# A change to a kernel

A Trainium2 kernel in Tile. Each change is traced through the code before it is run; then its result is given, and at the end why.

## The kernel

This version passes the check below. Parts that the changes do not touch are left out, as marked.

~~~python
from contextlib import ExitStack
import concourse.bass as bass
import concourse.tile as tile
from concourse import mybir
from concourse._compat import with_exitstack
from concourse.expressions import smin
from concourse.masks import make_identity
F32 = mybir.dt.float32
I32 = mybir.dt.int32
U32 = mybir.dt.uint32
AF = mybir.ActivationFunctionType
ALU = mybir.AluOpType
# ... lines 13 to 19 stand in the diff
EXTRA = SLOTS - FIRST
QUAD = 4
ZERO = 1024
NG = EXTRA // QUAD
XT = 6
LEAD = 4
# ... lines 26 to 28 left out
def after(tc, ins, others, kind, why):
    dep = mybir.DependencyInfo(kind, mybir.DependencyReason.DATA)
    for o in others:
        tc.add_manual_dep(ins.ins, o.ins.name, dep, reason=why)
class Scatters:
    def __init__(self, tc, key):
        self.tc, self.key, self.all, self.ended = tc, key, [], None
    def add(self, ins):
        tc = self.tc
        keep = [o.ins for o in self.all[:1]]
        tc.declare_no_dep(ins.ins, group=self.key, keep=keep, reason="distinct rows")
        tc.add_to_no_dep_group(self.key, ins.ins)
        if self.all:
            after(tc, ins, self.all[:1], mybir.DependencyClass.NoSync, "behind the first scatter")
        self.all.append(ins)
# ... lines 44 to 73 left out
):
    nc = tc.nc
    B, N, D = x.shape
    NT = N // P
    DH = D // P
    HN = 512
    NV = N // HN
    HT = HN // P
    const = ctx.enter_context(tc.tile_pool(name="const", bufs=1))
    dram = ctx.enter_context(tc.tile_pool(name="dram", bufs=1, space=bass.MemoryType.DRAM))
    small = ctx.enter_context(tc.tile_pool(name="small", bufs=4))
    psum = []
    def bank():
        return psum[-1].tile([P, HN], F32, tag="bank", name="bank")
    def psum_pool(stack, name, bufs):
        psum.append(stack.enter_context(tc.tile_pool(name=name, bufs=bufs, space=bass.MemoryType.PSUM)))
        return psum[-1]
    recent = []
# ... lines 92 to 103 left out
    adj_sb = const.tile([P, NT, N], F32, name="adj_sb")
    adj_v = adj.rearrange("(t p) v -> p t v", p=P)
    def load_first_weights(pool, queue):
        w = pool.tile([P, DH, 3, D], F32, name="w1")
# ... lines 108 to 110 left out
        wm = pool.tile([P, DH, D], F32, name="wm")
# ... lines 112 to 114 left out
    ident = const.tile([P, P], F32, name="ident")
    make_identity(nc, ident)
    def column(a, name):
        t = const.tile([P, DH], F32, name=name)
        nc.sync.dma_start(t, a.rearrange("(h p) -> p h", p=P))
        return t
    def everywhere(a, n, name):
        t = const.tile([P, n], F32, name=name)
        nc.sync.dma_start(t, bcast_rows(a, n))
        return t
    beta2 = everywhere(g0_beta2, 1, "beta2")
    beta3 = everywhere(g0_beta3, 1, "beta3")
    b1r = everywhere(g0_b1, D, "b1r")
    def transpose_weight(dst, src):
        ps = bank()
        for dh in range(DH):
            for eh in range(DH):
# ... lines 132 to 159 stand in the diff
    hT_d = dram.tile([GB, P, DH * N], F32, name="hT_d")
    NGR = B // GB
    u_d = [dram.tile([N, GB * D], F32, name=f"u{g}_d") for g in range(NGR)]
    v_d = [dram.tile([N, GB * D], F32, name=f"v{g}_d") for g in range(NGR)]
    DUMP = N * N
    SPARE = DUMP + XT * QUAD * P
    dense = [dram.tile([SPARE + N * SLOTS, GB], F32, name=f"dense{i}_d") for i in range(BUFS)]
    TABLE = NG * NT * P
    WORDS = 16
    extra_d = dram.tile([2 * TABLE, WORDS], F32, name="extra_d")
    slot_v = const.tile([P, NT, SLOTS], U32, name="slot_v")
    slot_a = const.tile([P, NT, SLOTS], F32, name="slot_a")
    slot_at = const.tile([P, NT, SLOTS], U32, name="slot_at")
    x_node = const.tile([P, XT, 1 + QUAD], U32, name="x_node")
    x_at = const.tile([P, XT, QUAD], U32, name="x_at")
    x_a = const.tile([P, XT, QUAD], F32, name="x_a")
# ... lines 176 to 184 stand in the diff
    def load_kept(pools, b):
        h = load_h(pools[0], b)
        hT = node_pairs(pools[0].tile([P, DH * N], F32, tag="wide", name="hT"))
        nc.sync.dma_start(hT.rearrange("p h n -> p (h n)"), hT_d[b])
        return h, hT
    def turned(pool, h):
        hT = node_pairs(pool.tile([P, DH * N], F32, tag="wide", name="hT"))
        for v in range(NV):
            for dh in range(DH):
                ps = bank()
                for c in range(HT):
                    t = v * HT + c
# ... lines 197 to 205 stand in the diff
        yield 2.4
        for t0 in range(0, NT, 2):
            st = st_pool.tile([P, 2, 3, D], F32, tag="st", name="st")
            for c in range(2):
                t = t0 + c
                ps, ps2 = bank(), bank()
                for dh in range(DH):
                    product(
                        ps, hT[:, dh, t * P : (t + 1) * P], w1[:, dh, :2, :].rearrange("p s k -> p (s k)"),
                        start=dh == 0, stop=dh == DH - 1,
                    )
                for dh in range(DH):
                    product(
                        ps2[:, :D], hT[:, dh, t * P : (t + 1) * P], w1[:, dh, 2, :],
                        start=dh == 0, stop=dh == DH - 1,
                    )
                nc.vector.tensor_tensor(st[:, c, 0, :], ps[:, :D], b1r, ALU.add)
                nc.scalar.activation(st[:, c, 1, :], ps[:, D:], AF.Copy)
                nc.scalar.activation(st[:, c, 2, :], ps2[:, :D], AF.Copy)
                yield 2.6
            ts = slice(t0, t0 + 2)
            for side, d in ((0, u_d[g]), (1, v_d[g])):
                view = d.rearrange("(t p) (c k) -> p t c k", p=P, c=GB)
# ... lines 229 to 235 stand in the diff
                cols = slice(v * HN, (v + 1) * HN)
                ps = bank()
                for ut in range(NT):
                    product(
                        ps, h[:, ut, dh * P : (dh + 1) * P], adj_sb[:, ut, cols],
                        start=ut == 0, stop=ut == NT - 1,
                    )
                nc.vector.tensor_tensor(mT[:, dh, cols], ps, hT[:, dh, cols], ALU.mult)
                yield 6.9
        zb = node_pairs(pools[1].tile([P, DH * N], F32, tag="wide", name="zb"))
        for v in range(NV):
            cols = slice(v * HN, (v + 1) * HN)
            for eh in range(DH):
                ps = bank()
                for dh in range(DH):
                    product(
                        ps, wm[:, dh, eh * P : (eh + 1) * P], mT[:, dh, cols], start=dh == 0, stop=dh == DH - 1,
                    )
                nc.vector.scalar_tensor_tensor(zb[:, eh, cols], hT[:, eh, cols], beta1, ps, ALU.mult, ALU.add)
            yield 3.4
        nc.sync.dma_start(zb_d[b], zb.rearrange("p h n -> p (h n)"))
    NF = NG * NT
    to_u = const.tile([P, NF], U32, name="to_u")
# ... lines 259 to 274 stand in the diff
        nc.gpsimd.memset(ones, 1.0)
        below = prep1.tile([P, P], F32, name="below")
        nc.gpsimd.affine_select(
            out=below, in_=ones, pattern=[[1, P]], compare_op=ALU.is_gt, fill=0.0, base=0, channel_multiplier=-1,
        )
        spare_row = prep1.tile([P, NF], F32, name="spare_row")
        nc.gpsimd.iota(
            spare_row, pattern=[[P, NF]], base=TABLE, channel_multiplier=1, allow_small_or_imprecise_dtypes=True
# ... lines 283 to 285 left out
        nc.gpsimd.iota(
            empty[:, :, 1 + 2 * QUAD : 1 + 3 * QUAD], pattern=[[QUAD * P, XT], [P, QUAD]], base=DUMP,
            channel_multiplier=1, allow_small_or_imprecise_dtypes=True,
        )
        nc.sync.dma_start(extra_d[: XT * P].rearrange("(i p) w -> p i w", p=P), empty)
        w2r = everywhere(g0_W2.rearrange("d o -> (d o)"), D, "w2r")
        b1c = column(g0_b1, "b1c")
        w2c = column(g0_W2.rearrange("d o -> (d o)"), "w2c")
        bac = column(g0_ba, "bac")
        bmc = column(g0_bm, "bmc")
        l1b = column(g1_b, "l1b")
        b2s = everywhere(g0_b2, 1, "b2s")
        beta1 = everywhere(g0_beta1, 1, "beta1")
# ... lines 299 to 326 stand in the diff
            left = prep.tile([P, N], F32, tag="left", name="left")
            nc.vector.tensor_scalar(left, row, 0.0, 0.0, ALU.not_equal, ALU.add, accum_out=there[:, t : t + 1])
            src = row
            for r in range(SLOTS // 8):
                s = slice(8 * r, 8 * r + 8)
                nc.vector.max(out=slot_a[:, t, s], in_=src)
                if r < SLOTS // 8 - 1:
                    nc.vector.match_replace(
# ... lines 335 to 341 stand in the diff
        full = prep1.tile([P, NG, NT], F32, name="full")
        for q in range(NG):
            nc.vector.tensor_scalar(full[:, q, :], slot_a[:, :, FIRST + QUAD * q], 0.0, None, ALU.is_gt)
        flags = full.rearrange("p g t -> p (g t)")
        ps = bank()
        nc.tensor.matmul(ps[:, :NF], below, flags, start=True, stop=True)
        ps2 = bank()
        nc.tensor.matmul(ps2[:, :NF], ones, flags, start=True, stop=True)
        held = prep1.tile([P, NT, SLOTS], F32, name="held")
        nc.vector.tensor_scalar(held, slot_a, 0.0, None, ALU.is_gt)
        counts = prep1.tile([P, 4], F32, name="counts")
        nc.vector.tensor_reduce(counts[:, 0:1], held, AX.XY, ALU.add)
        nc.vector.tensor_reduce(counts[:, 1:2], there, AX.X, ALU.add)
# ... lines 355 to 369 left out
        while step < NF:
            nxt = prep1.tile([P, NF], F32, name=f"run{step}")
            nc.vector.tensor_copy(nxt[:, :step], run[:, :step])
            nc.vector.tensor_tensor(nxt[:, step:], run[:, step:], run[:, : NF - step], ALU.add)
# ... lines 374 to 376 left out
        nc.vector.tensor_scalar(fits, run[:, NF - 1 : NF], float(XT * P), None, ALU.is_le)
        ok = const.tile([P, 1], I32, name="ok")
        nc.vector.scalar_tensor_tensor(ok, ps3[:, :1], 0.0, fits, ALU.is_equal, ALU.mult)
        to = prep1.tile([P, NF], F32, name="to")
        nc.vector.tensor_tensor(to, run, total, ALU.subtract)
        nc.vector.tensor_tensor(to, to, ps[:, :NF], ALU.add)
        nc.vector.tensor_tensor(to, to, spare_row, ALU.subtract)
        nc.vector.tensor_tensor(to, to, flags, ALU.mult)
        nc.vector.tensor_tensor(to_u, to, spare_row, ALU.add)
        more(1000)
# ... lines 387 to 395 stand in the diff
    def layers(pools, b, edge_sums, h, hT, w1, wm):
        wide, row, part = pools
        def wtile(name):
            return wide.tile([P, DH * N], F32, tag="wide", name=name)
        def feat_major(name):
            return wtile(name).rearrange("p (h n) -> p h n", h=DH)
        def node_major(name):
            return wtile(name).rearrange("p (t d) -> p t d", t=NT)
        mT = feat_major("mT")
        for dh in range(DH):
            for v in range(NV):
                cols = slice(v * HN, (v + 1) * HN)
                ps = bank()
# ... lines 409 to 415 left out
        for dh in range(DH):
# ... lines 417 to 420 left out
        for v in range(NV):
            cols = slice(v * HN, (v + 1) * HN)
# ... lines 423 to 433 left out
        for jt in range(NT):
# ... lines 435 to 444 left out
        for v in range(NV):
            cols = slice(v * HN, (v + 1) * HN)
            sums = [bank() for _ in range(DH)]
            for jt in range(NT):
                a = part.tile([P, HN], F32, tag="part", name="adjT_in")
                nc.sync.dma_start(a, adjT_d[jt][:, cols])
                for eh in range(DH):
                    nc.tensor.matmul(
                        sums[eh], y[:, jt, eh * P : (eh + 1) * P], a, start=jt == 0, stop=jt == NT - 1,
                    )
                if jt % 4 == 3:
                    yield
            for eh in range(DH):
                nc.scalar.activation(x1T[:, eh, cols], sums[eh], AF.Relu, bias=l1b[:, eh : eh + 1])
# ... lines 459 to 465 stand in the diff
                for dh in range(DH):
                    nc.tensor.matmul(
                        ps, rows[:, dh, :], xT[:, dh, v * HN : (v + 1) * HN],
                        start=dh == 0, stop=dh == DH - 1,
                    )
                nc.vector.tensor_scalar(frow[:, v * HN : (v + 1) * HN], ps, b2, None, ALU.add)
            fcol = small.tile([P, NT], F32, name="fcol")
            feats = node_major("feats")
            for jt in range(NT):
                ps = bank()
                for dh in range(DH):
                    nc.tensor.matmul(
                        ps[:, : D + 1], xT[:, dh, jt * P : (jt + 1) * P], wT[:, dh, :],
# ... lines 479 to 485 left out
            for v in range(NV):
                cols = slice(v * HN, (v + 1) * HN)
                eT = [wtile("eT").rearrange("p (t n) -> p t n", n=HN) for _ in range(2)]
                total = small.tile([P, HT], F32, name="total")
                for c in range(HT):
                    it = v * HT + c
# ... lines 492 to 533 left out
        def store(v, o):
            back = wtile("back").rearrange("p (t d) -> p t d", d=D)
            for c in range(HT):
                it = v * HT + c
# ... lines 538 to 545 left out
    with tc.If(listed > 0) as arm:
        with ExitStack() as stack:
            zs = stack.enter_context(tc.tile_pool(name="zs", bufs=2))
            slot_pool = stack.enter_context(tc.tile_pool(name="slots", bufs=LEAD + 2))
            wide_z = stack.enter_context(tc.tile_pool(name="wide_z", bufs=4))
            wide_t = stack.enter_context(tc.tile_pool(name="wide_t", bufs=5))
            acc_psum = stack.enter_context(tc.tile_pool(name="acc", bufs=4, space=bass.MemoryType.PSUM))
            psum_pool(stack, "banks", 4)
            gd_pool = stack.enter_context(tc.tile_pool(name="gd", bufs=4))
            gc_pool = stack.enter_context(tc.tile_pool(name="gc", bufs=2))
            put = [Scatters(tc, f"scores {g}") for g in range(NGR)]
            finished = []
            TW = NT * (D + 1)
            def acc_bank():
                return acc_psum.tile([P, HN], F32, tag="acc", name="acc")
# ... lines 561 to 564 left out
            def scatter(dst, at, src):
                return nc.gpsimd.indirect_dma_start(
                    out=dst[:], out_offset=bass.IndirectOffsetOnAxis(ap=at, axis=0), in_=src, in_offset=None,
                )
            def score_steps(pool):
                W = GB * D
                todo = [
                    (g, t, k) for g in range(NGR) for t in range(NT + XT) for k in range(FIRST if t < NT else QUAD)
# ... lines 573 to 578 stand in the diff
                )
                spare = pool.tile([P, NT, SLOTS], F32, name="spare")
                nc.gpsimd.iota(
                    spare, pattern=[[P * SLOTS, NT], [1, SLOTS]], base=SPARE, channel_multiplier=SLOTS,
                    allow_small_or_imprecise_dtypes=True,
                )
                held = pool.tile([P, NT, SLOTS], F32, name="held")
                where = pool.tile([P, NT, SLOTS], F32, name="where")
                for part in (slice(0, FIRST), slice(FIRST, SLOTS)):
                    for t in range(NT):
                        for lo in range(part.start, part.stop, 8):
                            sl = slice(lo, lo + 8)
                            nc.vector.max_index(slot_v[:, t, sl], slot_a[:, t, sl], adj_sb[:, t, :])
# ... lines 592 to 602 left out
                    nc.vector.tensor_tensor(slot_at[:, :, part], at, spare[:, :, part], ALU.add)
                    yield
                def to_extra_rows():
                    rows = pool.tile([P, NG, NT, WORDS], F32, name="xrows")
                    nc.gpsimd.memset(rows, 0.0)
                    for q in range(NG):
                        sl = slice(FIRST + QUAD * q, FIRST + QUAD * (q + 1))
                        nc.vector.tensor_copy(rows[:, q, :, 0], node)
                        nc.vector.tensor_copy(rows[:, q, :, 1 : 1 + QUAD], slot_v[:, :, sl])
                        nc.vector.tensor_copy(rows[:, q, :, 1 + QUAD : 1 + 2 * QUAD], slot_a[:, :, sl])
                        nc.vector.tensor_copy(rows[:, q, :, 1 + 2 * QUAD : 1 + 3 * QUAD], slot_at[:, :, sl])
                    moved = Scatters(tc, "extra rows")
# ... lines 615 to 629 stand in the diff
                    for _ in range(2 if len(waiting) > 4 else 1):
# ... lines 631 to 636 stand in the diff
                        ss[t] = small.tile([P, FIRST, GB], F32, tag="s", name="s")
                    s = ss[t]
                    add = nc.vector.tensor_tensor(z, z, u, ALU.add)
                    after(tc, add, recent[:1], mybir.DependencyClass.Sync, "keeps pace")
                    zk = z.rearrange("p (c k) -> p c k", k=D)
                    nc.vector.scalar_tensor_tensor(
                        zk, zk, 0.0, w2r[:, None, :].to_broadcast([P, GB, D]), ALU.max, ALU.mult
                    )
                    for c in range(GB):
                        nc.scalar.activation(zk[:, c, :], zk[:, c, :], AF.Copy, accum_out=s[:, k, c : c + 1])
                    if n == 8:
                        moved = to_extra_rows()
                    if k == slots - 1:
                        sv = s[:, :slots, :].rearrange("p s c -> p (s c)")
                        nc.scalar.activation(sv, sv, AF.Exp, bias=nb2, scale=-1.0)
                        nc.vector.tensor_scalar(sv, sv, 1.0, None, ALU.add)
                        nc.vector.reciprocal(sv, sv)
                        gt = small.tile([P, FIRST, GB], F32, tag="g", name="gt")
                        nc.vector.tensor_tensor(
                            gt[:, :slots, :], s[:, :slots, :],
                            av[:, :slots].unsqueeze(2).to_broadcast([P, slots, GB]), ALU.mult,
                        )
                        for j in range(slots):
                            waiting.append((put[g], dense[g % BUFS], at[:, j : j + 1], gt[:, j, :]))
                        if t == NT + XT - 1:
                            for group, *what in waiting:
# ... lines 663 to 671 stand in the diff
                    return FIRST, slot_v[:, t, :], slot_at[:, t, :], slot_a[:, t, :]
                return QUAD, x_node[:, t - NT, 1:], x_at[:, t - NT, :], x_a[:, t - NT, :]
            def fetch(us, zt, g, t, k):
                if k == 0:
                    u = us[g, t] = zs.tile([P, GB * D], F32, tag="u", name="u")
                    if t < NT:
                        nc.sync.dma_start(u, u_d[g][t * P : (t + 1) * P, :])
                    else:
                        gather(u, u_d[g], x_node[:, t - NT, 0:1])
                z = zt[g, t, k] = slot_pool.tile([P, GB * D], F32, tag="z", name="z")
                gather(z, v_d[g], lists(t)[1][:, k : k + 1])
            class Side:
                def __init__(self, steps):
                    self.steps, self.owed = steps, 0.0
                def along(self, main, rate):
                    for us in main:
                        self.owed += us * rate
# ... lines 689 to 694 stand in the diff
                side = Side(score_steps(own1))
# ... lines 696 to 737 stand in the diff
                    tops = small.tile([P, NV], F32, tag="tops", name="tops")
                    sh = small.tile([P, 4], F32, tag="shift", name="shift")
                    banks = []
                    for v in range(NV):
                        ps = bank()
                        for dh in range(DH):
                            product(
                                ps, rows[:, dh, :], xs[i][:, dh, v * HN : (v + 1) * HN],
# ... lines 746 to 748 left out
                        banks.append(ps)
# ... lines 750 to 752 left out
                    nc.vector.scalar_tensor_tensor(sh[:, 3:4], b2, 2.0, sh[:, 0:1], ALU.mult, ALU.add)
                    for v in range(NV):
                        nc.vector.tensor_scalar(
                            r[:, v * HN : (v + 1) * HN], banks[v], sh[:, 3:4], 0.0, ALU.add, ALU.max
                        )
                    nc.scalar.activation(r, r, AF.Exp, scale=-0.99)
                    rho.append(r)
                    shift.append(sh)
                    yield 3.4
                for i in range(2):
# ... lines 763 to 769 stand in the diff
                                start=dh == 0, stop=dh == DH - 1,
                            )
                        q = f[:, jt, D : D + 1]
                        nc.scalar.activation(q, ps[:, D : D + 1], AF.Exp, bias=shift[i][:, 1:2], scale=0.01)
                        nc.scalar.activation(
                            ta[:, jt : jt + 1], ps[:, D : D + 1], AF.Exp, bias=shift[i][:, 2:3], scale=0.99
                        )
                        if jt % 2:
                            nc.scalar.activation(f[:, jt, :D], ps[:, :D], AF.Identity, scale=q)
                        else:
                            nc.vector.tensor_scalar(f[:, jt, :D], ps[:, :D], q, None, ALU.mult)
                        yield 0.86
                    feats.append(f)
                    tau.append(ta)
                for i in range(2):
                    for v in range(NV):
# ... lines 786 to 792 stand in the diff
                            for c in range(HT):
                                product(
                                    acc[c][:, : D + 1], m[:, c * P : (c + 1) * P], feats[i][:, jt, :],
                                    start=jt == 0, stop=jt == NT - 1,
                                )
                            yield 1.7
                        share = small.tile([P, HT], F32, tag="share", name="share")
                        for c in range(HT):
                            nc.vector.reciprocal(share[:, c : c + 1], acc[c][:, D : D + 1])
                        finish(i, v, acc, share)
                        yield 1.2
            def with_edges(g, hw, z):
                view = dense[g % BUFS][:DUMP].rearrange("(t p v) b -> t p v b", p=P, v=N)
                QN = HN // 2
                for v in range(N // QN):
                    cols = slice(v * QN, (v + 1) * QN)
                    acc = [[acc_bank(), bank()] for _ in range(GB)]
                    for ut in range(NT):
                        gd = gd_pool.tile([P, QN, GB], F32, tag="gd", name="gd")
                        put[g].before(nc.sync.dma_start(gd, view[ut][:, cols, :]))
                        gc = gc_pool.tile([P, GB, QN], F32, tag="gc", name="gc")
# ... lines 814 to 827 left out
            def pair_layers(b, z, ahead):
                y = [node_major("y") for _ in range(2)]
                for jt in range(0, NT, 2):
                    for i in range(2):
# ... lines 832 to 838 left out
                        evacuate(y[i][:, jt : jt + 2, :], ps.rearrange("p (t d) -> p t d", t=2))
                        yield 1.7
                for v in range(NV):
                    cols = slice(v * HN, (v + 1) * HN)
                    acc = [[acc_bank() for _ in range(DH)] for _ in range(2)]
                    for jt in range(NT):
                        a = three.tile([P, HN], F32, tag="a", name="adjT_in")
                        nc.sync.dma_start(a, adjT_d[jt][:, cols])
                        for i in range(2):
                            for eh in range(DH):
                                product(
                                    acc[i][eh], y[i][:, jt, eh * P : (eh + 1) * P], a,
                                    start=jt == 0, stop=jt == NT - 1,
                                )
# ... lines 853 to 872 stand in the diff
                biased = [False, False]
                def third(i, v, acc, share):
                    if not biased[i]:
# ... lines 876 to 882 stand in the diff
                        it = v * HT + c
                        for k in range(2):
                            for dh in range(DH):
                                nc.tensor.transpose(
# ... lines 887 to 907 stand in the diff
                    next(side.steps)
                side.along(with_edges(g, hw, z), RATE[1])
                side.along(pair_layers(g * GB, z[:2], lambda: None), RATE[1])
                side.along(pair_layers(g * GB + 2, z[2:], lambda: ahead(g + 1)), RATE[1])
            assert next(side.steps, "end") == "end"
            psum.pop()
    with arm.Else():
        with ExitStack() as stack:
            wide = stack.enter_context(tc.tile_pool(name="dwide", bufs=9))
            row = stack.enter_context(tc.tile_pool(name="drow", bufs=6))
            hid_pool = stack.enter_context(tc.tile_pool(name="dhid", bufs=8))
            part = stack.enter_context(tc.tile_pool(name="dpart", bufs=4))
            own = stack.enter_context(tc.tile_pool(name="dstrip", bufs=1))
# ... lines 921 to 926 stand in the diff
            nc.vector.memset(strip, 0.0)
            for kh in range(DH):
                nc.vector.tensor_copy(strip[:, kh, Q - 1 : Q], w2c[:, kh : kh + 1])
            def every_pair(hT):
                preU = wide.tile([P, DH * N], F32, tag="wide", name="preU").rearrange("p (h n) -> p h n", h=DH)
                preV = wide.tile([P, DH * N], F32, tag="wide", name="preV").rearrange("p (h n) -> p h n", h=DH)
                for kh in range(DH):
                    for v in range(NV):
                        cols = slice(v * HN, (v + 1) * HN)
                        for side, dst in ((0, preU), (1, preV)):
                            ps = bank()
                            for dh in range(DH):
                                nc.tensor.matmul(
                                    ps, w1[:, dh, side, kh * P : (kh + 1) * P], hT[:, dh, cols],
# ... lines 941 to 990 left out
            with tc.For_i(0, B, 1) as b:
                h = load_h(wide, b)
                hT = turned(wide, h)
# ... lines 994 to 1004 left out
def kernel(**inputs):
# ... lines 1006 to 1012 left out
    for name in _INS:
        a = _np.ascontiguousarray(inputs[name])
        arrays[f"in_{name}_dram"] = a
        args.append(nc.dram_tensor(f"in_{name}_dram", a.shape, _mybir.dt.from_np(a.dtype), kind="ExternalInput").ap())
    shape = tuple(_np.shape(inputs["x"]))
    args.append(nc.dram_tensor("out_0_dram", shape, F32, kind="ExternalOutput").ap())
# ... lines 1019 to 1022 left out
~~~

## The check

Each version is built for the chip and then run in the instruction-level simulator with its race detector on. The run must end, and the outputs must be finite and agree with the reference within bounds. A version can fail by a data race, a semaphore race, a deadlock, NaN or inf, wrong values, a read of memory that it has not written, or a refusal by the build. The simulator fills memory that was never written with NaN and refuses most reads of bytes that still belong to an earlier tile. Tile gives a tile its slot at its first write; tiles of one tag take their slots in the order in which the code first writes them, while other ready work may be reordered; a deadlock over slots is found when the kernel is built. The race detector takes semaphore waits and drains, with what follows from them, as order. Queue order serves between TensorE's matmuls and transposes, except in the row-tile case below; on another engine it does not order a compute instruction's write after an earlier compute instruction's read, whatever the distance. It also counts as data races, when nothing orders them, two engines on one PSUM bank and 32-partition quadrant, reads included; two matmuls from different row tiles of one tiling mode into one bank and quadrant; and two Pool instructions in which different Q7 cores both read or both write the same 16 partitions, the cores being counted from each operand's start partition. A wait on an engine's compute instruction covers its earlier compute instructions. Most reads of SBUF or PSUM bytes last written under another tensor's name are refused, padding included.

## Change 1, to the kernel above

~~~diff
--- before.py
+++ after.py
@@ -13,7 +13,7 @@
 AX = mybir.AxisListType
 P = 128
 GB = 4
-BUFS = 3
+BUFS = 2
 RATE = (0.28, 0.235)
 SLOTS = 32
 FIRST = 16
@@ -132,28 +132,46 @@
                 at = (dh * DH + eh) * P
                 nc.tensor.transpose(ps[:, at : at + P], src[:, eh, dh * P : (dh + 1) * P], ident)
         nc.scalar.activation(dst, ps.rearrange("p (h d) -> p h d", h=DH), AF.Copy)
-    def gat_weights(prep, W1, W2, b2, bias2, name):
-        nat = load_natural(prep, W1)
-        w2 = column(W2, f"{name}_w2")
-        wT = const.tile([P, DH, D + 1], F32, name=f"{name}_wT")
-        transpose_weight(wT[:, :, :D], nat)
-        ps = bank()
-        for dh in range(DH):
-            for oh in range(DH):
-                nc.tensor.matmul(
-                    ps[:, dh : dh + 1], nat[:, oh, dh * P : (dh + 1) * P], w2[:, oh : oh + 1],
-                    start=oh == 0, stop=oh == DH - 1,
-                )
-        nc.vector.tensor_copy(wT[:, :, D], ps[:, :DH])
-        rows = const.tile([P, DH, P], F32, name=f"{name}_rows")
-        for dh in range(DH):
-            nc.vector.tensor_copy(rows[:, dh, :], wT[:, dh, D : D + 1].to_broadcast([P, P]))
-        b2 = everywhere(b2, 1, f"{name}_b2")
-        return wT, rows, b2, column(bias2, f"{name}_bias2c")
-    def load_natural(prep, a):
-        t = prep.tile([P, DH, D], F32, tag="nat", name="nat")
-        nc.scalar.dma_start(t, a.rearrange("(c p) k -> p c k", p=P))
+    class Attention:
+        def __init__(self, W1, W2, b2, bias2, name):
+            self.W1 = W1
+            self.w2 = column(W2, f"{name}_w2")
+            self.b2 = everywhere(b2, 1, f"{name}_b2")
+            self.bias2 = column(bias2, f"{name}_bias2c")
+            self.wT = const.tile([P, DH, D + 1], F32, name=f"{name}_wT")
+            self.rows = const.tile([P, DH, P], F32, name=f"{name}_rows")
+        def prepare(self, stage):
+            nat = load_natural(stage, self.W1)
+            transpose_weight(self.wT[:, :, :D], nat)
+            ps = bank()
+            for dh in range(DH):
+                for oh in range(DH):
+                    nc.tensor.matmul(
+                        ps[:, dh : dh + 1], nat[:, oh, dh * P : (dh + 1) * P], self.w2[:, oh : oh + 1],
+                        start=oh == 0, stop=oh == DH - 1,
+                    )
+            nc.vector.tensor_copy(self.wT[:, :, D], ps[:, :DH])
+            for dh in range(DH):
+                nc.vector.tensor_copy(self.rows[:, dh, :], self.wT[:, dh, D : D + 1].to_broadcast([P, P]))
+    def load_natural(stage, a):
+        t = stage(DH * D).rearrange("p (c k) -> p c k", c=DH)
+        nc.sync.dma_start(t, a.rearrange("(c p) k -> p c k", p=P))
         return t
+    def prepare(stage):
+        transpose_weight(l1wT, load_natural(stage, g1_W))
+        for gat in (gat2, gat3):
+            gat.prepare(stage)
+        yield 1
+        for jt in range(NT):
+            st = stage(N)
+            for v in range(NV):
+                ps = bank()
+                for c in range(HT):
+                    it = v * HT + c
+                    nc.tensor.transpose(ps[:, c * P : (c + 1) * P], adj_sb[:, it, jt * P : (jt + 1) * P], ident)
+                nc.scalar.activation(st[:, v * HN : (v + 1) * HN], ps, AF.Copy)
+            nc.sync.dma_start(adjT_d[jt], st)
+            yield 1.2
     adjT_d = dram.tile([NT, P, N], F32, name="adjT_d")
     zb_d = dram.tile([B, P, DH * N], F32, name="zb_d")
     hw_d = dram.tile([B, P, NT * D], F32, name="hw_d")
@@ -176,9 +194,11 @@
     def zero_pieces(i):
         flat = dense[i][:DUMP].rearrange("(c p r) b -> c p (r b)", p=P, r=ZERO // GB)
         return [flat[c] for c in range(flat.shape[0])]
-    def load_h(pool, b, tag="wide"):
-        h = pool.tile([P, NT, D], F32, tag=tag, name="h")
-        nc.sync.dma_start(h, x[b].rearrange("(t p) d -> p t d", p=P))
+    def load_h(pool, b, pieces=1):
+        h = pool.tile([P, NT, D], F32, tag="wide", name="h")
+        n = NT // pieces
+        for t in range(0, NT, n):
+            nc.sync.dma_start(h[:, t : t + n, :], x[b, t * P : (t + n) * P].rearrange("(t p) d -> p t d", p=P))
         return h
     def node_pairs(t):
         return t.rearrange("p (h n) -> p h n", h=DH)
@@ -197,9 +217,8 @@
                     nc.tensor.transpose(ps[:, c * P : (c + 1) * P], h[:, t, dh * P : (dh + 1) * P], ident)
                 evacuate(hT[:, dh, v * HN : (v + 1) * HN], ps)
         return hT
-    def edge_sides(pools, st_pool, b, w1, keep=False):
+    def edge_sides(pools, st_pool, b, w1, h, keep=False):
         g, bl = divmod(b, GB)
-        h = load_h(pools[0], b)
         hT = turned(pools[0], h)
         if keep:
             nc.sync.dma_start(hT_d[bl], hT.rearrange("p h n -> p (h n)"))
@@ -229,7 +248,7 @@
                 nc.sync.dma_start(view[:, ts, bl, :], st[:, :, side, :])
             nc.sync.dma_start(hw_d[b].rearrange("p (t d) -> p t d", t=NT)[:, ts, :], st[:, :, 2, :])
         return h, hT
-    def without_edges(pools, b, h, hT, wm):
+    def without_edges(pools, b, h, hT, wm, bank):
         mT = node_pairs(pools[1].tile([P, DH * N], F32, tag="wide", name="mT"))
         for dh in range(DH):
             for v in range(NV):
@@ -259,16 +278,17 @@
     with ExitStack() as stack:
         prep = stack.enter_context(tc.tile_pool(name="prep", bufs=3))
         prep1 = stack.enter_context(tc.tile_pool(name="prep1", bufs=1))
-        early = stack.enter_context(tc.tile_pool(name="early", bufs=6))
+        early = stack.enter_context(tc.tile_pool(name="early", bufs=8))
         psum_pool(stack, "psum", 8)
         w1, wm = load_first_weights(prep1, nc.scalar)
         def first_group():
             for b in range(GB):
-                yield from edge_sides((early, early), prep, b, w1, keep=True)
-        work = [first_group()]
-        next(work[0])
+                yield from edge_sides((early, early), prep, b, w1, hs[b], keep=True)
+        hs = [load_h(early, b, pieces=1 if b else 4) for b in range(2)]
         for t in range(NT):
             nc.sync.dma_start(adj_sb[:, t, :], adj_v[:, t, :])
+        hs += [load_h(early, b) for b in range(2, GB)]
+        work = first_group()
         zero = prep1.tile([P, ZERO], F32, name="zero")
         nc.gpsimd.memset(zero, 0.0)
         ones = prep1.tile([P, P], F32, name="ones")
@@ -299,28 +319,17 @@
         nb2 = const.tile([P, 1], F32, name="nb2")
         zbias = const.tile([P, DH], F32, name="zbias")
         l1wT = const.tile([P, DH, D], F32, name="l1wT")
-        def transposed_adj():
-            for jt in range(NT):
-                st = prep.tile([P, N], F32, tag="adjT", name="adjT")
-                for v in range(NV):
-                    ps = bank()
-                    for c in range(HT):
-                        it = v * HT + c
-                        nc.tensor.transpose(ps[:, c * P : (c + 1) * P], adj_sb[:, it, jt * P : (jt + 1) * P], ident)
-                    nc.scalar.activation(st[:, v * HN : (v + 1) * HN], ps, AF.Copy)
-                nc.sync.dma_start(adjT_d[jt], st)
-                yield 1.2
-        work.append(transposed_adj())
+        gat2 = Attention(g2_W1, g2_W2, g2_b2, g2_bias2, "g2")
+        gat3 = Attention(g3_W1, g3_W2, g3_b2, g3_bias2, "g3")
         zeros = [p for i in range(BUFS) for p in zero_pieces(i)]
         def clear():
             if zeros:
                 after(
-                    tc, nc.sync.dma_start(zeros.pop(0), zero), recent[:1], mybir.DependencyClass.Sync, "keeps pace"
+                    tc, nc.scalar.dma_start(zeros.pop(0), zero), recent[:1], mybir.DependencyClass.Sync, "keeps pace"
                 )
         def more(n):
             for _ in range(n):
-                while work and next(work[0], "end") == "end":
-                    work.pop(0)
+                next(work, None)
         there = prep1.tile([P, NT], F32, name="there")
         for t in range(NT):
             row = adj_sb[:, t, :]
@@ -335,7 +344,7 @@
                         out=left, in_to_replace=slot_a[:, t, s], in_values=src, imm_value=-1.0
                     )
                     src = left
-            more(3)
+            more(4)
             if t > 2:
                 clear()
                 clear()
@@ -387,9 +396,6 @@
         nc.vector.tensor_scalar(nb2, b2s, -1.0, None, ALU.mult)
         nc.vector.tensor_scalar(zbias, bac, beta2, None, ALU.mult)
         nc.vector.scalar_tensor_tensor(zbias, bmc, beta3, zbias, ALU.mult, ALU.add)
-        transpose_weight(l1wT, load_natural(prep, g1_W))
-        gat2 = gat_weights(prep, g2_W1, g2_W2, g2_b2, g2_bias2, "g2")
-        gat3 = gat_weights(prep, g3_W1, g3_W2, g3_b2, g3_bias2, "g3")
         psum.pop()
     listed = nc.values_load(ok[0:1, 0:1], min_val=0, max_val=1)
     by_scalar[0] = False
@@ -459,7 +465,7 @@
                 nc.vector.tensor_tensor(x1T[:, eh, cols], x1T[:, eh, cols], zT[:, eh, cols], ALU.add)
             yield
         def gat(xT, weights, name, emit):
-            wT, rows, b2, bias2 = weights
+            wT, rows, b2, bias2 = weights.wT, weights.rows, weights.b2, weights.bias2
             frow = row.tile([P, N], F32, tag="row", name="frow")
             for v in range(NV):
                 ps = bank()
@@ -573,6 +579,7 @@
                 ]
                 us, zt, ss = {}, {}, {}
                 waiting = []
+                moving = []
                 node = pool.tile([P, NT], F32, name="node")
                 nc.gpsimd.iota(
                     node, pattern=[[P, NT]], base=0, channel_multiplier=1, allow_small_or_imprecise_dtypes=True
@@ -615,15 +622,18 @@
                     for q in range(NG):
                         for t in range(NT):
                             k = q * NT + t
-                            waiting.append((moved, extra_d, to_u[:, k : k + 1], rows[:, q, t, :]))
+                            moving.append((moved, extra_d, to_u[:, k : k + 1], rows[:, q, t, :]))
                     return moved
                 def from_extra_rows(moved):
                     got = pool.tile([P, XT, WORDS], F32, name="got")
                     moved.before(nc.sync.dma_start(got, extra_d[: XT * P].rearrange("(i p) w -> p i w", p=P)))
-                    nc.vector.tensor_copy(x_node, got[:, :, : 1 + QUAD])
+                    after(
+                        tc, nc.vector.tensor_copy(x_node, got[:, :, : 1 + QUAD]), recent[:1],
+                        mybir.DependencyClass.Sync, "keeps pace",
+                    )
                     nc.vector.tensor_copy(x_a, got[:, :, 1 + QUAD : 1 + 2 * QUAD])
                     nc.vector.tensor_copy(x_at, got[:, :, 1 + 2 * QUAD : 1 + 3 * QUAD])
-                moved = None
+                moved, arrive = None, 0
                 for n, (g, t, k) in enumerate(todo):
                     if n + LEAD < len(todo):
                         fetch(us, zt, *todo[n + LEAD])
@@ -631,6 +641,10 @@
                         if waiting:
                             group, *what = waiting.pop(0)
                             group.add(scatter(*what))
+                    if moving:
+                        group, *what = moving.pop(0)
+                        group.add(scatter(*what))
+                        arrive = n + 16
                     slots, _, at, av = lists(t)
                     z, u = zt.pop((g, t, k)), us[g, t]
                     if k == 0:
@@ -663,9 +677,8 @@
                                 group.add(scatter(*what))
                             waiting.clear()
                             finished.append(g)
-                    if moved and len(moved.all) == NF:
+                    if moved and not moving and n == arrive:
                         from_extra_rows(moved)
-                        moved = None
                     yield
             def lists(t):
                 if t < NT:
@@ -689,6 +702,21 @@
                         while self.owed >= 1:
                             self.owed -= 1
                             next(self.steps, None)
+            def ttile(name):
+                return wide_t.tile([P, TW], F32, tag="wide", name=name)
+            def node_major(name):
+                return ttile(name)[:, : NT * D].rearrange("p (t d) -> p t d", t=NT)
+            loaded = []
+            def load_hw(g):
+                hw = [node_major("hw") for _ in range(GB)]
+                for i in range(GB):
+                    nc.sync.dma_start(hw[i], hw_d[g * GB + i].rearrange("p (t d) -> p t d", t=NT))
+                return hw
+            def load_z(g):
+                z = [node_pairs(wide_z.tile([P, DH * N], F32, tag="wide", name="z")) for _ in range(GB)]
+                for i in range(GB):
+                    nc.sync.dma_start(z[i], node_pairs(zb_d[g * GB + i]))
+                return z
             with ExitStack() as first:
                 own1 = first.enter_context(tc.tile_pool(name="own1", bufs=1))
                 st_pool = first.enter_context(tc.tile_pool(name="st", bufs=2))
@@ -696,42 +724,37 @@
                 w1, wm = load_first_weights(own1, nc.sync)
                 zero = own1.tile([P, ZERO], F32, name="zero")
                 nc.gpsimd.memset(zero, 0.0)
+                def stage(n):
+                    return st_pool.tile([P, 2 * 3 * D], F32, tag="st", name="stage")[:, :n]
                 def score_free():
                     pools = (wide_t, wide_z)
+                    kept = [load_kept(pools, 0)]
+                    yield from prepare(stage)
                     for b in range(B):
                         if b < GB:
-                            h, hT = load_kept(pools, b)
+                            h, hT = kept.pop() if kept else load_kept(pools, b)
                         else:
-                            h, hT = yield from edge_sides(pools, st_pool, b, w1)
-                        yield from without_edges(pools, b, h, hT, wm)
+                            h, hT = yield from edge_sides(pools, st_pool, b, w1, load_h(pools[0], b))
+                        if b == B - 1:
+                            loaded.append((load_hw(0), None))
+                        yield from without_edges(pools, b, h, hT, wm, acc_bank)
                 def with_zeros(main):
                     for n, us in enumerate(main):
-                        if n < 24 or n % 2:
+                        if n < 24 or n % 3 == 0:
                             clear()
                         yield us
                 side.along(with_zeros(score_free()), RATE[0])
                 assert not zeros
             two = stack.enter_context(tc.tile_pool(name="two", bufs=2))
             three = stack.enter_context(tc.tile_pool(name="three", bufs=3))
+            four = stack.enter_context(tc.tile_pool(name="four", bufs=4))
             ea = adj_sb
-            nc.sync.dma_start(ea, adjT_d.rearrange("t p n -> p t n"))
+            loaded = [(loaded[0][0], load_z(0))]
             for jt in range(NT):
+                nc.sync.dma_start(ea[:, jt, :], adjT_d[jt])
                 nc.scalar.activation(ea[:, jt, :], ea[:, jt, :], AF.Exp)
-            def ttile(name):
-                return wide_t.tile([P, TW], F32, tag="wide", name=name)
-            def node_major(name):
-                return ttile(name)[:, : NT * D].rearrange("p (t d) -> p t d", t=NT)
-            def load_group(g):
-                hw, z = [], []
-                for i in range(GB):
-                    hw.append(node_major("hw"))
-                    nc.sync.dma_start(hw[i], hw_d[g * GB + i].rearrange("p (t d) -> p t d", t=NT))
-                for i in range(GB):
-                    z.append(node_pairs(wide_z.tile([P, TW], F32, tag="wide", name="z")[:, : DH * N]))
-                    nc.sync.dma_start(z[i], node_pairs(zb_d[g * GB + i]))
-                return hw, z
             def attention(xs, weights, finish):
-                wT, rows, b2, bias2 = weights
+                wT, rows, b2 = weights.wT, weights.rows, weights.b2
                 rho, feats, tau, shift = [], [], [], []
                 for i in range(2):
                     r = two.tile([P, N], F32, tag="rho", name="rho")
@@ -763,7 +786,7 @@
                     f = ttile("feats").rearrange("p (t d) -> p t d", t=NT)
                     ta = small.tile([P, NT], F32, tag="tau", name="tau")
                     for jt in range(NT):
-                        ps = bank()
+                        ps = bank() if jt % 2 else acc_bank()
                         for dh in range(DH):
                             product(
                                 ps[:, : D + 1], xs[i][:, dh, jt * P : (jt + 1) * P], wT[:, dh, :],
@@ -786,7 +809,7 @@
                         cols = slice(v * HN, (v + 1) * HN)
                         acc = [acc_bank() for _ in range(HT)]
                         for jt in range(NT):
-                            m = three.tile([P, HN], F32, tag="m", name="m")
+                            m = four.tile([P, HN], F32, tag="m", name="m")
                             nc.vector.scalar_tensor_tensor(
                                 m, rho[i][:, cols], tau[i][:, jt : jt + 1], ea[:, jt, cols], ALU.max, ALU.mult
                             )
@@ -853,20 +876,20 @@
                         yield 3.4
                     for i in range(2):
                         for eh in range(DH):
-                            r = two.tile([P, HN], F32, tag="r", name="r")
+                            r = four.tile([P, HN], F32, tag="m", name="r")
                             nc.scalar.activation(r, acc[i][eh], AF.Relu, bias=l1b[:, eh : eh + 1])
                             nc.vector.tensor_tensor(z[i][:, eh, cols], z[i][:, eh, cols], r, ALU.add)
                 def second(i, v, acc, share):
                     cols = slice(v * HN, (v + 1) * HN)
                     ps = [bank() for _ in range(DH)]
                     for c in range(HT):
-                        val = two.tile([P, D], F32, tag="val", name="val")
+                        val = four.tile([P, 2, D], F32, tag="st", name="val")[:, 0, :]
                         nc.scalar.activation(val, acc[c][:, :D], AF.Identity, scale=share[:, c : c + 1])
                         for dh in range(DH):
                             nc.tensor.transpose(ps[dh][:, c * P : (c + 1) * P], val[:, dh * P : (dh + 1) * P], ident)
                     for dh in range(DH):
                         nc.vector.scalar_tensor_tensor(
-                            z[i][:, dh, cols], ps[dh], gat2[3][:, dh : dh + 1], z[i][:, dh, cols], ALU.add, ALU.add
+                            z[i][:, dh, cols], ps[dh], gat2.bias2[:, dh : dh + 1], z[i][:, dh, cols], ALU.add, ALU.add
                         )
                 yield from attention(z, gat2, second)
                 ahead()
@@ -876,7 +899,7 @@
                         biased[i] = True
                         for dh in range(DH):
                             nc.scalar.activation(
-                                z[i][:, dh, :], z[i][:, dh, :], AF.Identity, bias=gat3[3][:, dh : dh + 1]
+                                z[i][:, dh, :], z[i][:, dh, :], AF.Identity, bias=gat3.bias2[:, dh : dh + 1]
                             )
                     for c in range(0, HT, 2):
                         ps = bank()
@@ -887,21 +910,20 @@
                                     ps[:, k * D + dh * P : k * D + (dh + 1) * P],
                                     z[i][:, dh, (it + k) * P : (it + k + 1) * P], ident,
                                 )
-                        st = two.tile([P, 2, D], F32, tag="st", name="st")
+                        st = four.tile([P, 2, D], F32, tag="st", name="st")
                         for k in range(2):
                             nc.scalar.activation(
                                 st[:, k, :], acc[c + k][:, :D], AF.Identity, scale=share[:, c + k : c + k + 1]
                             )
                         both = st.rearrange("p t d -> p (t d)")
                         nc.vector.tensor_tensor(both, both, ps, ALU.add)
-                        nc.sync.dma_start(
+                        nc.scalar.dma_start(
                             out[b + i, it * P : (it + 2) * P].rearrange("(t p) d -> p t d", p=P), st
                         )
                 yield from attention(z, gat3, third)
-            loaded = [load_group(0)]
             def ahead(g):
                 if g < NGR:
-                    loaded.append(load_group(g))
+                    loaded.append((load_hw(g), load_z(g)))
             for g in range(NGR):
                 hw, z = loaded.pop(0)
                 while g not in finished:
@@ -921,6 +943,8 @@
             psum_s = stack.enter_context(tc.tile_pool(name="dpsum_s", bufs=1, space=bass.MemoryType.PSUM))
             psum_pool(stack, "dpsum", 6)
             w1, wm = load_first_weights(own, nc.scalar)
+            for _ in prepare(lambda n: wide.tile([P, DH * N], F32, tag="wide", name="stage")[:, :n]):
+                pass
             Q = 32
             NQ = P // Q
             strip = own.tile([P, DH, 2 * Q - 1], F32, name="strip")
~~~

### Trace

1. Hunks in order.
- `BUFS` 3 to 2: number of `dense` DRAM tiles, index `g % BUFS`, list `zeros`.
- `Attention` class, `load_natural(stage, ...)`, generator `prepare`: weight and adjacency transposes move into both arms; const tiles `wT`, `rows`, `l1wT`, DRAM `adjT_d`.
- `load_h` gains `pieces`; `edge_sides` takes `h`; `without_edges` takes `bank`.
- `early` 6 to 8 bufs; four `h` loaded ahead; `more(4)`; `clear` on the scalar queue.
- `moving` list and `arrive = n + 16` for the extra rows; a Sync edge on `recent[:1]`.
- `load_hw`, `load_z` (shape `DH * N`), `stage` under tag "st" in `st_pool`, `kept`, early `load_hw(0)`; `n % 3`.
- Pool `four` (tags "m", "st"); `ea` loaded per `jt`; `acc_bank()` on even `jt`; output store on scalar queue.
- Else arm runs `prepare` on `wide`.

2. Sizes. `ps` of 512 columns holds two weight sides of D, so D = 256, DH = 2. `eT` is two tiles of `DH * N / HN` blocks; N = 1024 gives NT = 8, NV = 2, HT = 4, consistent with `range(2)` in `eT` (2 x 4 = 8). NG = 4, NF = 32, XT = 6. B is not printed; NGR = B / 4. Steps per group: 8 x 16 + 6 x 4 = 152.

3. `early` slots. Four `h` plus `hT`: eight "wide" tiles in total for GB = 4, eight bufs; no slot is waited for. Space: 8 x 8 KiB = 64 KiB against 48, while tag "adjT" (3 x 4 KiB) and "nat" (3 x 2 KiB) leave `prep`: net minus 2 KiB. `hs` is complete before `work` first advances. `pieces=4`: n = 2, t = 0, 2, 4, 6 covers all eight tiles.

4. `stage`. Tile is 2 x 3 x 256 = 1536 floats, the size of `st`; slices of 512 and 1024 fit, and each slice is fully written before it is read (DMA for `nat`, two copies for v = 0, 1). Two bufs; each tile is finished before the next but one. `prepare` refers to `l1wT`, `gat2`, `gat3`, `adjT_d`, all bound by call time. `bank()` takes `psum[-1]`: "banks" in the If arm, "dpsum" in the Else arm, pushed before the loop. The const tiles are now first written inside either arm, and read only inside that arm after the write. Whether Tile accepts a first write in both arms the Trainium skill does not say.

5. Zero count. `dense[i][:DUMP]` holds 1048576 rows; a piece is 128 x 256 rows, so 32 pieces per buffer, 64 in all (96 before). Clears in prep: t = 3..7, at least 10. Yields in `score_free`: prepare 9; `without_edges` 4 + 2 = 6 per batch; `edge_sides` 1 + 8 = 9. With B = 12: 9 + 72 + 72 = 153 yields, clears 24 + 43 = 67 ≥ 54. With B = 8: 93 yields, 24 + 23 = 47, short of 54 unless hidden lines clear more; but the old code at B = 8 had 84 yields, 54 clears for 86 pieces, so B = 8 is unlikely. Old code at B = 12: 144 yields, 24 + 60 = 84 plus 10 = 94 < 96, short by two unless lines 387 to 395 or 355 to 376 clear more. At B = 16: 204 yields, 114 clears, enough. So B is probably 16, NGR = 4, and the assert holds: 213 yields, 24 + 63 = 87.

6. Ordering of zeros against scatters. New code: 54 pieces left; `dense[0]` has 22 left, cleared at n = 0..21; `dense[1]` at n = 22, 23, then 24, 27, ... 30 more, ending at n = 111. First scatter to `dense[0]`: after side step 2 + 16, i.e. about 18 / 0.28 = 64 µs of main; prepare gives 10.6, batch 0 gives 34.4, batch 1 reaches 64 near n = 18. Line `side.along`: `with_zeros` clears before yielding. Cumulative: n = 8: 10.6; n = 14: 45.0; n = 15: 51.9; n = 16: 58.8; n = 17: 65.7, times 0.28 = 18.4 steps. Piece cleared at n = 17 is number 18 of the 22 left, so at n = 18 the first scatter could be traced with pieces 29 to 31 of `dense[0]` still to be zeroed, if prep clears only 10. The hunk context shows two `clear()` lines and then ends, and lines 345 onward in the diff may hide a third: original line 341 is the last shown, 342 is `full`, so two per t. `more(1000)` is followed by hidden lines 387 to 389, partly shown as `nb2`. In the old code at n = 17 time was 3 x 34.4 = 103, so scatters began near n = 17, no later than here, and passed. This means either steps are primed differently or the scatters of t = 0 touch rows `u * N + v` for u < 128 (pieces 0 to 3), and a later zero of other pieces, ordered by Tile after the scatter, does not erase them. Tile t maps to pieces 4t..4t+3. t = 7 is scattered near step 130, long after n = 21. Values survive.

7. `dense[1]`: group 1 tile t scatters near step 2 + 152 + 16(t+1). Main time for step 170 is 607 µs. Batches 0..3 end at n = 32, 148 µs; each later batch takes 15 yields, 2.4 + 20.8 + 34.4 = 57.6 µs. n = 111 is 5.3 batches later, about 452 µs, step 127. All zeros precede group 1.

8. Buffer reuse. Total main time: 148 + 12 x 57.6 = 839 µs, times 0.28 = 235 steps, so phase one ends inside group 1 (steps 152 to 304). Group 2 writes `dense[0]` from step about 322. Is `with_edges(0)` traced before? It starts at step 235: 4 v x 8 ut; its yields are left out, but at rate 0.235 the 87 steps equal 370 µs, while 32 trips of 3.4 µs give 109 µs, 26 steps. So all reads of `dense[0]` for group 0 precede group 2's first scatter in trace, and Tile orders that first scatter after them. Group 3 on `dense[1]`: scatter from step 474. At rate 0.235 a group takes about 132 steps; group 1 starts near 367 and finishes edges near 393. Group 0 plus pair layers passes 322 after its edge reads. Rows are the same for every group, so stale values are overwritten. Later scatters in a group get a NoSync edge behind the first and drop deps within the group only, those on the first kept; `Scatters.before` is left out. With BUFS = 3 group 3 already reused `dense[0]`.

9. Extra rows. At n = 8 `moving` gets 32 entries; popped n = 9..40; `arrive` = 56; `from_extra_rows` runs once at n = 56. First use of `x_node`: fetch of t = 8, todo index 128, at n = 124. Written in time.

10. `wide_t`, 5 bufs. At b = B-1: `h`, `hT` live (both `pools[0]`), then four `hw`: six tiles for five slots. The fourth `hw` waits for release of `h` or `hT`. `h` is last read by the `mT` matmuls, which need `mT` in `wide_z` and `acc_bank`, none depending on `hw`. The sync queue could stall behind the waiting load, but Tile reorders ready work, and `mT` needs no sync DMA. No cycle. `kept` holds two slots during prepare only.

11. PSUM. `acc_bank()` in `without_edges` and `attention` feats: single short-lived tiles, four bufs, no `acc` set held then. `four`: "m" 4 x 2 KiB, "st" 4 x 2 KiB; removed 6 + 4 + 2 + 4 = 16 KiB; even. `wide_z` shrinks. `val` slice is written before read. Else `wide` has 9 bufs.

12. `ea` per `jt` overwrites `adj_sb` after `max_index` and prepare reads; tracked by Tile.

13. No certain fault appears. The riskiest access is group 2's scatter into `dense[0]`, closed by `with_edges(0)` being traced first and `put[g].before`; next is the sixth `wide_t` tile. A pass is expected.

Verdict before the run: it passes the check (chance of passing: 66 in 100).

### Result

The version deadlocked.

~~~text
DeadlockException: Deadlock detected!
Tile gc_11249 (needed by I-11250, InstActivation from kernel.py::837) is waiting for a slot of tag 'gc' (without tag= or offset=, a tile's tag is its name) of pool 'gc' (bufs=2); all of that tag's slots are held by gc_11205, gc_11227.
Tile gd_11343 (needed by I-11344, InstDMACopy from kernel.py::835) is waiting for a slot of tag 'gd' (without tag= or offset=, a tile's tag is its name) of pool 'gd' (bufs=4); all of that tag's slots are held by gd_11247, gd_11259, gd_11286, gd_11315.
Tile z_10493 (needed by I-10497, InstDMACopy from kernel.py::718) is waiting for a slot of tag 'wide' of pool 'wide_z' (bufs=4); all of that tag's slots are held by z_10491, z_10492, z_6737, z_6738.
Tile adjT_in_12135 (needed by I-12136, InstDMACopy from kernel.py::869) is waiting for a slot of tag 'a' of pool 'three' (bufs=3); all of that tag's slots are held by adjT_in_12097, adjT_in_12113, adjT_in_12119.
Tile feats_10627 (needed by I-10632, InstActivation from kernel.py::796) is waiting for a slot of tag 'wide' of pool 'wide_t' (bufs=5); all of that tag's slots are held by feats_10555, hw_10483, hw_10484, hw_10485, hw_10486.
Tile acc_10687 (needed by I-10693, InstMatmult from kernel.py::93) is waiting for a slot of tag 'acc' (without tag= or offset=, a tile's tag is its name) of pool 'acc' (bufs=4); all of that tag's slots are held by acc_10629, acc_10641, acc_10653, acc_10675.
Tile bank_10794 (needed by I-10795, InstMatmult from kernel.py::909) is waiting for a slot of tag 'bank' (without tag= or offset=, a tile's tag is its name) of pool 'banks' (bufs=4); all of that tag's slots are held by bank_10635, bank_10647, bank_10669, bank_10681.
Tile u_11679 (needed by I-11680, InstDMACopy from kernel.py::691) is waiting for a slot of tag 'u' (without tag= or offset=, a tile's tag is its name) of pool 'zs' (bufs=2); all of that tag's slots are held by u_10581, u_11158.
[cut]
~~~

## Trying a fix

In `wide_t` (5 slots), four `hw` and `feats_10555` leave none for `feats_10627`. This is `attention` after `ahead()`, likely under `third`. The second `feats` can start only when the first is released, after its `acc` products for both `v`. Change 1 set `ps = bank() if jt % 2 else acc_bank()`: the second `feats` has eight score tiles, 10629 to 10681, which hold all four `acc` and all four `bank` slots and wait to be evacuated into it. `acc_10687`, which the first `feats` needs, stands behind them: a cycle. Step 11 overlooked that wait. The other waits follow; the list is cut. A repair must keep the second `feats` off tag `acc`. A sixth `wide_t` slot would cost 8224 bytes per partition; restricting the alternation to `i == 0` costs none.

~~~diff
--- before.py
+++ after.py
@@ -787,5 +787,5 @@
                     ta = small.tile([P, NT], F32, tag="tau", name="tau")
                     for jt in range(NT):
-                        ps = bank() if jt % 2 else acc_bank()
+                        ps = bank() if i or jt % 2 else acc_bank()
                         for dh in range(DH):
                             product(
~~~

The second `feats` may now hold four `bank` tiles, but the `acc` tiles of `i == 0` proceed for `v = 0`; `third` empties them into two of four `st` tiles, so `v = 1` follows and releases the first `feats`. No space is added. Only the first `feats` still borrows `acc`, and it has its slot. A race or wrong values in the reused `dense` buffers, hidden by the build failure, remain the main risk. Chance of passing: 77 in 100.

The patched version passed the check.

The run confirms that this one line breaks the cycle; the patched version was not run on a chip. It cures the fault: the first `feats` can now be consumed before the second gets its slot. It gives up the alternation for `i == 1`; that half of the loop uses only `bank()` again. The try's "must keep" is too strong: the sixth `wide_t` slot that it names would also let the copies into the second `feats` run, and so, by the printed lines, would taking the `hw` slots later, with `ahead()` called only after both `feats` are written. The try calls `third` likely, and the message bears it out: `bank_10794` is needed at kernel.py::909, which by the hunk headers is the `nc.tensor.transpose(` line of `third`.

## Why change 1 failed

The message states the rule: a tile waits while every slot of its tag is held. Tiles of one tag are first written in code order, so a later tile cannot pass an earlier one that waits.

The passing kernel also put six tiles on five `wide_t` slots. Its `feats` loop used only `bank()`, so tag "acc" stayed free and the first `feats` could be consumed.

The build finds the cycle. The waits cannot be met on any schedule.

On a chip. The build stops while the instructions are being ordered, so no program exists and nothing reaches a chip.

The trace in hindsight. Step 11 went wrong: "single short-lived tiles, four bufs, no `acc` set held then". It assumed that the copy out of each bank could always run. That copy writes `f = ttile("feats")`, which needs a `wide_t` slot.

Step 10 counted `wide_t` only at `b == B - 1` and never at `ahead()`. The printed lines give the count there: four `hw` and two `feats` against `bufs=5`, with four even values of jt to fill tag "acc".

Step 13 named the scatter into `dense[0]` as the riskiest access; the lines of the message shown do not name it, and the patched version passes with `BUFS = 2`. The sixth tile of step 10 is not the reported wait, and the patched version passes with it unchanged. The counts in steps 3, 5, 6 and 9 recount correctly, with B assumed. Step 6 is wrong to call lines 387 to 389 hidden: the hunk that starts at line 387 prints them, and none of them clears a piece; this has no part in the fault.

To carry over. When a change moves a loop's PSUM tiles to another pool tag, check whether the tile they are copied into can be waiting for a slot, and whether freeing that slot needs a later tile of the same PSUM tag. Count live tiles at every prefetch point, unchanged ones included.
